# A change to a kernel

A Trainium2 kernel in Tile for eight cores. Each change is traced through the code before it is run; then its result is given, and at the end why.

## The inputs

From the reference program:

~~~python
kernel_name = 'mk_perceiver_d1_seqx_r2_171e0f'
~~~

The reference program's inputs, by name, type and shape, before any split over the cores:

~~~text
x: bfloat16 [16, 64, 512]
ctx_1024: bfloat16 [16, 1601, 512]
L0_xattn_Wq: bfloat16 [512, 512]
L0_xattn_Wk: bfloat16 [512, 512]
L0_xattn_Wv: bfloat16 [512, 512]
L0_xattn_Wp: bfloat16 [512, 512]
L0_xattn_bp: bfloat16 [512]
L0_attn_Wq: bfloat16 [512, 512]
L0_attn_bq: bfloat16 [512]
L0_attn_Wk: bfloat16 [512, 512]
L0_attn_bk: bfloat16 [512]
L0_attn_Wv: bfloat16 [512, 512]
L0_attn_bv: bfloat16 [512]
L0_attn_Wo: bfloat16 [512, 512]
L0_attn_bo: bfloat16 [512]
L0_ffn_W_fc: bfloat16 [2048, 512]
L0_ffn_W_proj: bfloat16 [512, 2048]
~~~

## The kernel

This version passes the check below.

~~~python
from fractions import Fraction
import ml_dtypes
import numpy as np
import concourse.bass as bass
from concourse import mybir
from concourse.kernels.custom_comms.operand import DstId, remote_transfer
from concourse.libnrt import CoreAddress, get_dma_mask_from_physical, logical_to_physical_core_id
from concourse.masks import make_identity
B3 = ("core_a", "core_b", "hbm")
BF = mybir.dt.bfloat16
F32 = mybir.dt.float32
AF = mybir.ActivationFunctionType
OP = mybir.AluOpType
NH, HD, D, NQ, NK, NB = 16, 32, 512, 64, 1601, 2
FF = 2048
EPS = 1e-5
SC = HD ** -0.5
def input_shard_spec():
    return {"x": (B3, None, None), "ctx_1024": (B3, None, None)}
def lif_thresholds(beta=Fraction(9, 10), thr=Fraction(1), steps=5):
    pieces = [(None, None, Fraction(0), Fraction(0), 0)]
    for _ in range(steps):
        new = []
        for lo, hi, a, c, n in pieces:
            cuts = [lo]
            if a > 0:
                t = (thr - c) / a
                if (lo is None or t > lo) and (hi is None or t < hi):
                    cuts.append(t)
            cuts.append(hi)
            for l, h in zip(cuts, cuts[1:]):
                fired = (a > 0 and l is not None and a * l + c >= thr) or (a == 0 and c > thr)
                a2, c2 = beta * a + 1, beta * c - (thr if fired else 0)
                t = (thr - c2) / a2
                if (l is None or t > l) and (h is None or t < h):
                    new.append((l, t, a2, c2, n))
                    new.append((t, h, a2, c2, n + 1))
                else:
                    new.append((l, h, a2, c2, n + (l is not None and a2 * l + c2 >= thr)))
        pieces = new
    out = []
    for (_, h, _, _, n), (l, _, _, _, m) in zip(pieces, pieces[1:]):
        assert h == l and m >= n
        out += [float(h)] * (m - n)
    assert len(out) == steps and pieces[0][4] == 0
    return out
def tables():
    bf = ml_dtypes.bfloat16
    bias = -(2.0 ** np.linspace(-4.0, -0.3, NH))[:, None] * np.arange(NQ)[None, :]
    E = np.repeat(np.exp(bias).reshape(2, 2, 4, NQ).transpose(1, 3, 0, 2).reshape(128, 8)[:, :, None], HD, axis=2).astype(bf)
    ind = np.zeros((4, 128), bf)
    ali = np.zeros((4, 4, 2, NQ), bf)
    for half in range(2):
        a = np.stack([np.stack([bias[4 * (2 * gh + half) + r] for gh in range(2)]) for r in range(4)]) / SC
        hi = a.astype(bf)
        ali[half], ali[2 + half] = hi, (a - hi.astype(np.float64)).astype(bf)
        ind[half, half * 64:half * 64 + 64] = ind[2 + half, half * 64:half * 64 + 64] = 1
    sel = np.zeros((128, 2, NQ), bf)
    for r in range(4):
        for gh in range(2):
            sel[32 * r + gh, gh, :] = 1
    return {"E": E, "ind": ind, "ali": ali, "sel": sel}
def kernel(tc, ins, outs):
    nc = tc.nc
    PS = bass.MemoryType.PSUM
    x, ctx = ins["x"], ins["ctx_1024"]
    cf = ctx.rearrange("b s d -> (b s) d")
    xf = x.rearrange("b s d -> (b s) d")
    taus = lif_thresholds()
    consts = tables()
    with (
        tc.tile_pool(name="w", bufs=1) as wp,
        tc.tile_pool(name="work", bufs=1) as wk,
        tc.tile_pool(name="pt", bufs=3) as ptp,
        tc.tile_pool(name="pm", bufs=3, space=PS) as pm,
        tc.tile_pool(name="pa", bufs=1, space=PS) as pa,
    ):
        nc.scalar.preload_act_table_set("natural_log_exp_and_others")
        def wload(name, shape=(128, 4, 512)):
            return wp.tile(list(shape), BF, name=name)
        yT = wload("yT", (128, 4, NB * NK + 14))
        ytail = wload("ytail", (128, 4, 16))
        x_all = wload("x_all", (128, 512))
        x_row = wload("x_row", (64, 2, 512))
        Wk, Wv, Wq, Wp = (wload(n) for n in ("Wk", "Wv", "Wq", "Wp"))
        aq, ak, av, ao = (wload(n) for n in ("aqT", "akT", "avT", "aoT"))
        fc = wload("fcT", (128, 4, FF))
        pj = wload("pjT", (128, 16, 512))
        bpr, bor = wload("bpr", (64, 512)), wload("bor", (64, 512))
        bq, bk, bv = (wload(n, (128, 4)) for n in ("bq", "bk", "bv"))
        E, ind, ali, sel = (wload(n, c.shape) for n, c in consts.items())
        def natural(w):
            return w.rearrange("(k p) e -> p k e", p=128)
        def tr(out, in_):
            nc.sync.dma_start_transpose(out=out, in_=in_)
        def ytr(a, b):
            tr(yT[:, :, a:b], cf[a:b, :])
        wk_in = natural(ins["L0_xattn_Wk"])
        nc.scalar.dma_start(out=Wk[:, :, 0:256], in_=wk_in[:, :, 0:256])
        ytr(0, 256)
        nc.scalar.dma_start(out=Wk[:, :, 256:512], in_=wk_in[:, :, 256:512])
        ytr(256, 512)
        nc.scalar.dma_start(out=x_all[:], in_=xf)
        nc.scalar.dma_start(out=Wv[:], in_=natural(ins["L0_xattn_Wv"]))
        ytr(512, 1024)
        nc.scalar.dma_start(out=Wq[:], in_=natural(ins["L0_xattn_Wq"]))
        for a, b in ((1024, 1616), (1616, 2128), (2128, 2640), (2640, 3200)):
            ytr(a, b)
        tr(ytail[:], cf[3186:3202, :])
        nc.gpsimd.tensor_copy(yT[:, :, 3200:3202], ytail[:, :, 14:16])
        nc.sync.dma_start(out=Wp[:], in_=natural(ins["L0_xattn_Wp"]))
        nc.sync.dma_start(out=x_row[:], in_=x.rearrange("b s d -> s b d"))
        nc.sync.dma_start(out=bpr[:], in_=ins["L0_xattn_bp"][:].partition_broadcast(64))
        nc.sync.dma_start(out=bor[:], in_=ins["L0_attn_bo"][:].partition_broadcast(64))
        for t, (n, c) in zip((E, ind, ali, sel), consts.items()):
            nc.sync.dma_start(out=t[:], in_=nc.inline_tensor(c, name="tbl_" + n)[:])
        with nc.allow_non_contiguous_dma(reason="small bias columns"):
            for t, n in ((bq, "bq"), (bk, "bk"), (bv, "bv")):
                nc.sync.dma_start(out=t[:], in_=ins["L0_attn_" + n].rearrange("(k p) -> p k", p=128))
        for t, n in ((aq, "Wq"), (ak, "Wk"), (av, "Wv"), (ao, "Wo")):
            tr(t[:], ins["L0_attn_" + n][:, :])
        for i in range(4):
            tr(fc[:, :, i * 512:(i + 1) * 512], ins["L0_ffn_W_fc"][i * 512:(i + 1) * 512, :])
        for i in range(4):
            tr(pj[:, i * 4:(i + 1) * 4, :], ins["L0_ffn_W_proj"][:, i * 512:(i + 1) * 512])
        ident = wload("ident", (128, 128))
        make_identity(nc, ident[:])
        ones = wload("ones", (128, 32))
        nc.gpsimd.memset(ones[:], 1.0)
        epsc = wp.tile([128, 1], F32, name="epsc")
        nc.gpsimd.memset(epsc[:], EPS)
        negm = wload("negm", (128, 4, 32))
        nc.gpsimd.memset(negm[:], 0.0)
        def mm(shape, dtype=F32, tag="mm"):
            return pm.tile(list(shape), dtype, tag=tag, name=tag)
        turn = [""]
        def wtile(shape, dtype, tag):
            tag = tag + turn[0]
            return wk.tile(list(shape), dtype, tag=tag, name=tag)
        def ln_apply_T(X, mv, n, tag, then=lambda: None):
            rs = wtile([n, 2], F32, "rs")
            nc.scalar.activation(rs[:, 0:1], mv[:, 1:2], AF.Ln, bias=epsc[:n, :])
            nc.scalar.activation(rs[:, 1:2], rs[:, 0:1], AF.Exp, scale=-0.5)
            xn = wtile([n, 512], BF, "xn" + tag)
            for c in range(2):
                nc.vector.tensor_scalar(xn[:, c * 256:(c + 1) * 256], X[c], mv[:, 0:1], rs[:, 1:2], OP.subtract, OP.mult)
            then()
            yield
            tp = mm([128, 4, n], BF)
            for k in range(4):
                nc.tensor.transpose(tp[:, k, :], xn[:, k * 128:(k + 1) * 128], ident[:n, :n])
            xT = wtile([128, 4, n], BF, "xT" + tag)
            nc.vector.tensor_copy(xT[:], tp[:])
            return xT
        def recip(out, in_, tag):
            l = wtile([128, 256], F32, tag)
            nc.scalar.activation(l[:], in_, AF.Ln)
            nc.scalar.activation(out, l[:], AF.Exp, scale=-1.0)
        KT = wload("KT", (128, 4, NK))
        V = wload("V", (128, 13, 512))
        QT = wload("QT", (128, 4, 128))
        res = wload("res", (128, 2, 256))
        def kproj(b, c):
            k0 = b * NK + c * 512
            k1 = min(k0 + 512, (b + 1) * NK)
            parts = [(k0, k1)] if b or c else [(0, 256), (256, 512)]
            for g2 in ((0, 1), (2, 3)):
                for a, e in parts:
                    for g in g2:
                        p = mm([128, 512])
                        for k in range(4):
                            nc.tensor.matmul(p[:, :e - a], lhsT=Wk[:, k, g * 128:(g + 1) * 128], rhs=yT[:, k, a:e], start=k == 0, stop=k == 3)
                        (nc.scalar.copy if g == 3 else nc.vector.tensor_copy)(KT[:, g, a - b * NK:e - b * NK], p[:, :e - a])
                        yield
        def vproj(b, t):
            k0 = b * NK + t * 128
            n = min(128, (b + 1) * NK - k0)
            p = mm([128, 512])
            for k in range(4):
                nc.tensor.matmul(p[:n, :], lhsT=yT[:, k, k0:k0 + n], rhs=Wv[:, k, :], start=k == 0, stop=k == 3)
            (nc.scalar.copy if t % 2 else nc.vector.tensor_copy)(V[:n, t, :], p[:n, :])
        def scores(b, ts):
            sc = pa.tile([128, 4, 512], F32, tag="sc", name="sc")
            for i, t in enumerate(ts):
                k0 = t * 128
                n = min(128, NK - k0)
                for g in range(4):
                    for r in range(4):
                        nc.tensor.matmul(sc[:n, r, i * 256 + g * 64:i * 256 + g * 64 + 64], lhsT=KT[r * 32:(r + 1) * 32, g, k0:k0 + n],
                                         rhs=QT[r * 32:(r + 1) * 32, g, b * 64:(b + 1) * 64], start=True, stop=True, tile_position=(r * 32, 0))
            n = min(128, NK - ts[0] * 128)
            pt = ptp.tile([128, 4, 512], BF, tag="pt", name="pt")
            w = 256 * len(ts)
            nc.scalar.activation(pt[:n, :, :w], sc[:n, :, :w], AF.Exp, scale=SC)
            if len(ts) == 1:
                return pt, pt
            ps = ptp.tile([128, 4, 256], BF, tag="ps", name="ps")
            nc.vector.tensor_add(ps[:], pt[:, :, 0:256], pt[:, :, 256:512])
            return pt, ps
        def pv(b, ts, pts, acc):
            pt, ps = pts
            for i, t in enumerate(ts):
                n = min(128, NK - t * 128)
                last = t == 12
                for g in range(4):
                    for r in range(4):
                        h = 4 * g + r
                        nc.tensor.matmul(acc[r * 32:(r + 1) * 32, g * 64:(g + 1) * 64], lhsT=V[:n, t, h * 32:(h + 1) * 32],
                                         rhs=pt[:n, r, i * 256 + g * 64:i * 256 + (g + 1) * 64], start=t == 0 and g == 0, stop=last,
                                         tile_position=(0, r * 32), skip_group_check=True)
            for r in range(4):
                nc.tensor.matmul(acc[r * 32:(r + 1) * 32, 256:512], lhsT=ones[:n, :], rhs=ps[:n, r, 0:256],
                                 start=False, stop=last, tile_position=(0, r * 32), skip_group_check=True)
        accs, fill = {}, []
        def xattn(b):
            pend = None
            for c in range(7):
                ts = [2 * c, 2 * c + 1] if c < 6 else [12]
                if b == 0 and c < 2:
                    yield from kproj(0, c)
                elif c % 2 == 0 and (b or c > 2):
                    yield from kproj(b, c // 2)
                if b == 0 and c == 0:
                    pro = prologue()
                    for t in range(4):
                        next(pro, None)
                        vproj(b, t)
                elif b or c > 1:
                    for t in ts:
                        vproj(b, t)
                        yield
                pt = scores(b, ts)
                if pend:
                    if b not in accs:
                        accs[b] = pa.tile([128, 512], F32, tag="acc", name="acc")
                    pv(b, *pend, accs[b])
                yield c == 6 or None
                pend = (ts, pt)
            pv(b, *pend, accs[b])
            yield
        bo2 = wp.tile([64, 512], F32, name="bo2")
        bvr = wload("bvr", (128, 4, 64))
        def prologue():
            st = wtile([128, 6], F32, "st")
            nc.vector.bn_stats(st[:], x_all[:])
            mv = wtile([128, 2], F32, "mv")
            nc.vector.bn_aggr(mv[:], st[:])
            xT = yield from ln_apply_T([x_all[:, 0:256], x_all[:, 256:512]], mv, 128, "a")
            yield
            p = mm([128, 4, 128])
            for g in range(4):
                for k in range(4):
                    nc.tensor.matmul(p[:, g, :], lhsT=Wq[:, k, g * 128:(g + 1) * 128], rhs=xT[:, k, :], start=k == 0, stop=k == 3)
            nc.vector.tensor_copy(QT[:], p[:])
            yield
        def side():
            nc.gpsimd.tensor_copy(bvr[:], bv[:].unsqueeze(2).to_broadcast([128, 4, 64]))
            p = mm([64, 512])
            for k in range(4):
                nc.tensor.matmul(p[:], lhsT=bvr[:, k, :], rhs=ao[:, k, :], start=k == 0, stop=k == 3)
            nc.vector.tensor_add(bo2[:], p[:], bor[:])
        def two_banks(n, w):
            t = pa.tile([128, 4, 512], F32, tag="sc", name="sc")
            return [t[:n, i, 0:w] for i in range(2)]
        def out_proj(aT, W, add, split, banks=None):
            w = 512 // split
            X = banks or [mm([64, w])[:] for _ in range(split)]
            st = wtile([64, split, 6], F32, "st2")
            for c in range(split):
                for i, a in enumerate(add):
                    nc.tensor.matmul(X[c], lhsT=ident[:64, :64], rhs=a[:, c * w:(c + 1) * w], start=i == 0, stop=False)
            yield
            for c in range(split):
                for g in range(4):
                    nc.tensor.matmul(X[c], lhsT=aT[:, g, :], rhs=W[:, g, c * w:(c + 1) * w], start=False, stop=g == 3)
                nc.vector.bn_stats(st[:, c, :], X[c])
            mv = wtile([64, 2], F32, "mv2")
            nc.vector.bn_aggr(mv[:], st[:].rearrange("p a b -> p (a b)"))
            return [X[c * split // 2][:, c * 256 % w:c * 256 % w + 256] for c in range(2)] + X, mv
        def v4(ap):
            return ap.rearrange("p (g q) -> p g q", g=4)
        def tail(b):
            acc = accs[b]
            aT = wtile([128, 4, 64], BF, "aT")
            rec = wtile([128, 256], F32, "rec")
            recip(rec[:], acc[:, 256:512], "lns")
            nc.vector.tensor_tensor(aT[:], v4(acc[:, 0:256]), v4(rec[:]), OP.mult)
            x1, mv = yield from out_proj(aT, Wp, [x_row[:, b, :], bpr[:]], 1)
            x1s = wtile([64, 512], F32, "x1s")
            x1h, x1l = (wtile([64, 512], BF, n) for n in ("x1h", "x1l"))
            n1 = yield from ln_apply_T(x1, mv, 64, "b", lambda: nc.scalar.copy(x1s[:], x1[2]))
            nc.gpsimd.tensor_add(x1s[:], x1s[:], bo2[:])
            nc.gpsimd.tensor_copy(x1h[:], x1s[:])
            nc.gpsimd.tensor_sub(x1l[:], x1s[:], x1h[:])
            yield
            qk = []
            for w, bias, nm in ((aq, bq, "q2"), (ak, bk, "k2")):
                p = mm([128, 4, 64])
                for g in range(4):
                    for k in range(4):
                        nc.tensor.matmul(p[:, g, :], lhsT=w[:, k, g * 128:(g + 1) * 128], rhs=n1[:, k, :], start=k == 0, stop=k == 3)
                t = wtile([128, 4, 64], BF, nm)
                nc.vector.tensor_tensor(t[:], p[:], bias[:].unsqueeze(2).to_broadcast([128, 4, 64]), OP.add)
                qk.append(t)
            yield
            sq = pa.tile([128, 4, 512], F32, tag="sc", name="sc")
            for r in range(4):
                nc.tensor.matmul(sq[:, r, 0:128], lhsT=ind[:], rhs=ali[:, r, :, :], start=True, stop=False, skip_group_check=True)
            for g in range(4):
                for r in range(4):
                    h0 = (g % 2) * 64
                    nc.tensor.matmul(sq[h0:h0 + 64, r, (g // 2) * 64:(g // 2) * 64 + 64], lhsT=qk[0][r * 32:(r + 1) * 32, g, :], rhs=qk[1][r * 32:(r + 1) * 32, g, :],
                                     start=False, stop=True, tile_position=(r * 32, h0), skip_group_check=True)
            nc.vector.tensor_reduce(negm[:, :, 0:2], sq[:, :, 0:128].rearrange("p r (c k) -> p r c k", c=2), mybir.AxisListType.X, OP.max, negate=True)
            p = mm([128, 256])
            for k in range(4):
                for b2 in range(2):
                    nc.tensor.matmul(p[b2 * 64:(b2 + 1) * 64, :], lhsT=n1[:, k, :], rhs=av[:, k, :].rearrange("p (a b e) -> p b a e", a=2, b=2)[:, b2],
                                     start=k == 0, stop=k == 3, tile_position=(0, b2 * 64), skip_group_check=True)
            v2 = wtile([128, 8, HD], BF, "v2")
            nc.vector.tensor_tensor(v2[:], p[:].rearrange("p (h d) -> p h d", h=8), E[:], OP.mult)
            yield
            mp = mm([128, 128], BF)
            nc.tensor.transpose(mp[:], negm[:].rearrange("p r c -> p (r c)"), ident[:])
            mT = wtile([128, 128], BF, "mT")
            nc.vector.tensor_copy(mT[:], mp[:])
            sc = pa.tile([128, 4, 512], F32, tag="sc", name="sc")
            hs = [(a, b2, r) for a in range(2) for b2 in range(2) for r in range(4)]
            for a, b2, r in hs:
                nc.tensor.matmul(sc[b2 * 64:(b2 + 1) * 64, r, a * 64:(a + 1) * 64], lhsT=qk[1][r * 32:(r + 1) * 32, 2 * a + b2, :], rhs=qk[0][r * 32:(r + 1) * 32, 2 * a + b2, :],
                                 start=a == 0, stop=False, tile_position=(r * 32, b2 * 64), skip_group_check=True)
            for a, b2, r in hs:
                nc.tensor.matmul(sc[b2 * 64:(b2 + 1) * 64, r, a * 64:(a + 1) * 64], lhsT=sel[r * 32:(r + 1) * 32, a, :], rhs=mT[r * 32:(r + 1) * 32, b2 * 64:(b2 + 1) * 64],
                                 start=False, stop=True, tile_position=(r * 32, b2 * 64), skip_group_check=True)
            p2 = wtile([128, 4, 128], BF, "p2")
            nc.scalar.activation(p2[:], sc[:, :, 0:128], AF.Exp, scale=SC)
            yield
            o = pa.tile([128, 4, 512], F32, tag="sc", name="sc")
            for bank, lhs in ((2, E), (0, v2)):
                for a, b2, r in hs:
                    nc.tensor.matmul(o[r * 32:(r + 1) * 32, bank + b2, a * 64:(a + 1) * 64], lhsT=lhs[b2 * 64:(b2 + 1) * 64, a * 4 + r, :], rhs=p2[b2 * 64:(b2 + 1) * 64, r, a * 64:(a + 1) * 64],
                                     start=True, stop=True, tile_position=(b2 * 64, r * 32), skip_group_check=True)
            oT = wtile([128, 4, 64], BF, "oT")
            rec = wtile([128, 2, 128], F32, "rec2")
            ln2 = wtile([128, 2, 128], F32, "ln2")
            nc.scalar.activation(ln2[:], o[:, 2:4, 0:128], AF.Ln)
            nc.scalar.activation(rec[:], ln2[:], AF.Exp, scale=-1.0)
            nc.vector.tensor_tensor(oT[:].rearrange("p (a b) q -> p b a q", a=2), o[:, 0:2, 0:128].rearrange("p b (a q) -> p b a q", a=2),
                                    rec[:].rearrange("p b (a q) -> p b a q", a=2), OP.mult)
            x2, mv = yield from out_proj(oT, ao, [x1h[:], x1l[:]], b + 1)
            x5 = wtile([128, 256], F32, "x5")
            n2 = yield from ln_apply_T(x2, mv, 64, "c", lambda: [nc.scalar.mul(x5[c * 64:(c + 1) * 64, :], x2[c], 5.0) for c in range(2)])
            yield
            hT = wtile([128, 16, 64], BF, "hT")
            ys = []
            def ffn1(f4):
                p = mm([128, 4, 64])
                for f in range(4):
                    ff = f4 * 4 + f
                    for k in range(4):
                        nc.tensor.matmul(p[:, f, :], lhsT=fc[:, k, ff * 128:(ff + 1) * 128], rhs=n2[:, k, :], start=k == 0, stop=k == 3)
                rl = wtile([128, 4, 64], F32, "rl")
                nc.scalar.activation(rl[:], p[:], AF.Relu)
                nc.vector.tensor_tensor(hT[:, f4 * 4:(f4 + 1) * 4, :], rl[:], p[:], OP.mult)
            def ffn2(f4):
                if f4 == 0:
                    if b == 0:
                        y0 = mm([128, 256])
                    ys.extend([y0[:, c * 128:(c + 1) * 128] for c in range(2)] if b == 0 else two_banks(128, 128))
                for c, y in enumerate(ys):
                    for f in range(f4 * 4, f4 * 4 + 4):
                        for hf in range(2):
                            c0 = hf * 256 + c * 128
                            nc.tensor.matmul(y[hf * 64:(hf + 1) * 64, :], lhsT=hT[:, f, :], rhs=pj[:, f, c0:c0 + 128], start=f == 0 and (b or c) == b, stop=f == 15,
                                             tile_position=(0, hf * 64), skip_group_check=True)
            for stage, f4 in ((ffn1, 0), (ffn1, 1), (ffn1, 2), (ffn2, 0), (ffn1, 3), (ffn2, 1), (ffn2, 2)):
                stage(f4)
                yield
            ffn2(3)
            for tau in taus:
                for c, y in enumerate(ys):
                    xs = x5[:, c * 128:(c + 1) * 128]
                    nc.vector.scalar_tensor_tensor(xs, y, tau, xs, OP.is_gt, OP.add)
            for c in range(2):
                nc.vector.tensor_scalar(res[:, b, c * 128:(c + 1) * 128], x5[:, c * 128:(c + 1) * 128], 0.2, None, OP.mult)
            yield
        warm = wload("warm", (128, 512))
        nc.vector.memset(warm[:], 0.0)
        every = wload("every", (128, 8, 512))
        nc.gpsimd.memset(every[:], 0.0)
        of = outs[0].rearrange("(r b) s (h c) -> h s r b c", b=2, h=2)
        def send(cc, b):
            slot = cc.sems[b]
            cs = slice(b * 256, (b + 1) * 256)
            for arm in tc.SwitchCoreId([mybir.EngineType.Pool], n=128):
                rank = arm.logical % 8
                phys = [logical_to_physical_core_id(arm.logical - rank + r, arm.node_id_4) for r in range(8)]
                if rank == 0:
                    nc.gpsimd.tensor_copy(every[:, 0, cs], res[:, b, :])
                    if b == 0:
                        cc.wait_entry_barrier(synchronizes=[every[:, 1:8, :]])
                    n = sum(get_dma_mask_from_physical(p, phys[0]).bit_count() for p in phys[1:])
                    cc.wait_inc(slot, n, acquire=[every[:, 1:8, cs]])
                else:
                    to = CoreAddress.from_physical(phys[0])
                    cc.remote_dma_fused([remote_transfer(
                        dst_ids=[DstId(rid=to.rid, pnc=to.pnc)], dma_engine_mask=get_dma_mask_from_physical(phys[rank], phys[0]),
                        remote_sem=slot.sem, src=res[:, b, :], dst=every[:, rank, cs])])
        def store(b):
            for h in range(2):
                nc.sync.dma_start(out=of[h, :, :, b, :], in_=every[h * 64:(h + 1) * 64, :, b * 256:(b + 1) * 256])
        PE = {mybir.EngineType.PE}
        with tc.manual_schedule(engines=PE):
            pw = mm([128, 512])
            for _ in range(8):
                nc.tensor.matmul(pw[:], lhsT=warm[:, 0:128], rhs=warm[:], start=True, stop=True)
            u0, u1 = xattn(0), xattn(1)
            for mark in u0:
                if mark:
                    break
            next(u1)
            next(u0)
            side()
            t0, t1 = tail(0), tail(1)
            def step(t, k):
                turn[0] = k
                more = next(t, False) is None
                turn[0] = ""
                return more
            for i, mark in enumerate(u1, 1):
                for _ in range([1, 4, 9, 10, 11, 13, 22, 24, 28].count(i)):
                    step(t0, "0")
                if mark:
                    break
            i = 0
            for k in ['0', 'e', '1', '0', '1', 'f', '0', '0', '0', '0', 'd3', '1', 'd4', '1', '0', '1', 'd2', '1', '0', 'd3', '1', 'd8', '1', 'd18', '1', 'd4', '1', '1', '1', '1']:
                if k in "01":
                    step((t0, t1)[int(k)], k)
                elif k == "e":
                    next(u1)
                elif k == "f":
                    fill.append(pa.tile([128, 512], F32, tag="acc", name="acc"))
                    nc.tensor.matmul(fill[0][:, 256:512], lhsT=warm[:, 0:128], rhs=warm[:, 0:256], start=True, stop=True, skip_group_check=True)
                else:
                    for _ in range(int(k[1:])):
                        nc.tensor.matmul(fill[0][:, 256:512], lhsT=warm[:, 0:128], rhs=warm[:, 0:256], start=False, stop=True, skip_group_check=True)
            while step(t0, "0"):
                pass
        with tc.collective(replica_groups=[list(range(8))], shared_outs=[every[:, 1:8, :]], sems=2) as cc:
            send(cc, 0)
            with tc.manual_schedule(engines=PE):
                while step(t1, "1"):
                    pass
            send(cc, 1)
        store(0)
        store(1)
~~~

## The check

Each version is built for the chip and then run in the instruction-level simulator with its race detector on. The run must end, and the outputs must be finite and agree with the reference within bounds. A version can fail by a data race, a semaphore race, a deadlock, NaN or inf, wrong values, a read of memory that it has not written, or a refusal by the build. The simulator fills memory that was never written with NaN and refuses most reads of bytes that still belong to an earlier tile. Tile gives a tile its slot at its first write; tiles of one tag take their slots in the order in which the code first writes them, while other ready work may be reordered; a deadlock over slots is found when the kernel is built.

## Change 1, to the kernel above

~~~diff
--- before.py
+++ after.py
@@ -15,6 +15,7 @@
 FF = 2048
 EPS = 1e-5
 SC = HD ** -0.5
+SUM_RANGE = 1e13
 def input_shard_spec():
     return {"x": (B3, None, None), "ctx_1024": (B3, None, None)}
 def lif_thresholds(beta=Fraction(9, 10), thr=Fraction(1), steps=5):
@@ -142,6 +143,7 @@
             nc.scalar.activation(rs[:, 0:1], mv[:, 1:2], AF.Ln, bias=epsc[:n, :])
             nc.scalar.activation(rs[:, 1:2], rs[:, 0:1], AF.Exp, scale=-0.5)
             xn = wtile([n, 512], BF, "xn" + tag)
+            live[tag] = xn
             for c in range(2):
                 nc.vector.tensor_scalar(xn[:, c * 256:(c + 1) * 256], X[c], mv[:, 0:1], rs[:, 1:2], OP.subtract, OP.mult)
             then()
@@ -179,7 +181,7 @@
             for k in range(4):
                 nc.tensor.matmul(p[:n, :], lhsT=yT[:, k, k0:k0 + n], rhs=Wv[:, k, :], start=k == 0, stop=k == 3)
             (nc.scalar.copy if t % 2 else nc.vector.tensor_copy)(V[:n, t, :], p[:n, :])
-        def scores(b, ts):
+        def scores(b, ts, shift=None):
             sc = pa.tile([128, 4, 512], F32, tag="sc", name="sc")
             for i, t in enumerate(ts):
                 k0 = t * 128
@@ -187,7 +189,10 @@
                 for g in range(4):
                     for r in range(4):
                         nc.tensor.matmul(sc[:n, r, i * 256 + g * 64:i * 256 + g * 64 + 64], lhsT=KT[r * 32:(r + 1) * 32, g, k0:k0 + n],
-                                         rhs=QT[r * 32:(r + 1) * 32, g, b * 64:(b + 1) * 64], start=True, stop=True, tile_position=(r * 32, 0))
+                                         rhs=QT[r * 32:(r + 1) * 32, g, b * 64:(b + 1) * 64], start=True, stop=shift is None, tile_position=(r * 32, 0))
+                        if shift:
+                            nc.tensor.matmul(sc[:n, r, i * 256 + g * 64:i * 256 + g * 64 + 64], lhsT=shift[0][r * 32:(r + 1) * 32, g, :n],
+                                             rhs=shift[1][r * 32:(r + 1) * 32, :], start=False, stop=True, tile_position=(r * 32, 0))
             n = min(128, NK - ts[0] * 128)
             pt = ptp.tile([128, 4, 512], BF, tag="pt", name="pt")
             w = 256 * len(ts)
@@ -211,7 +216,10 @@
             for r in range(4):
                 nc.tensor.matmul(acc[r * 32:(r + 1) * 32, 256:512], lhsT=ones[:n, :], rhs=ps[:n, r, 0:256],
                                  start=False, stop=last, tile_position=(0, r * 32), skip_group_check=True)
-        accs, fill = {}, []
+        accs, fill, live = {}, [], {}
+        bad = wp.tile([128, 1], BF, name="bad")
+        nc.gpsimd.memset(bad[:], 0.0)
+        flag = wp.tile([1, 1], mybir.dt.int32, name="flag")
         def xattn(b):
             pend = None
             for c in range(7):
@@ -238,6 +246,31 @@
                 pend = (ts, pt)
             pv(b, *pend, accs[b])
             yield
+        def xattn_max(b):
+            nm = wtile([64, 4, 32], BF, "nm")
+            nc.vector.memset(nm[:], 0.0)
+            part = wtile([64, 4], F32, "part")
+            for g in range(4):
+                for r in range(4):
+                    for j in range(4):
+                        w = min(512, NK - j * 512)
+                        p = mm([64, 512])
+                        nc.tensor.matmul(p[:, :w], lhsT=QT[r * 32:(r + 1) * 32, g, b * 64:(b + 1) * 64], rhs=KT[r * 32:(r + 1) * 32, g, j * 512:j * 512 + w],
+                                         start=True, stop=True, tile_position=(r * 32, 0))
+                        nc.vector.tensor_reduce(part[:, j:j + 1], p[:, :w], mybir.AxisListType.X, OP.max)
+                    nc.vector.tensor_reduce(nm[:, r, g:g + 1], part[:], mybir.AxisListType.X, OP.max, negate=True)
+            mp = mm([128, 64], BF)
+            nc.tensor.transpose(mp[:], nm[:].rearrange("q r c -> q (r c)"), ident[:64, :64])
+            mT = wtile([128, 64], BF, "nmT")
+            nc.vector.tensor_copy(mT[:], mp[:])
+            rows = wtile([128, 4], F32, "rows")
+            nc.vector.tensor_reduce(rows[:], ident[:].rearrange("p (r c) -> p c r", r=4)[:, 0:4, :], mybir.AxisListType.X, OP.add)
+            pick = wtile([128, 4, 128], BF, "pick")
+            nc.vector.tensor_copy(pick[:], rows[:].unsqueeze(2).to_broadcast([128, 4, 128]))
+            accs[b] = pa.tile([128, 512], F32, tag="acc", name="acc")
+            for c in range(7):
+                ts = [2 * c, 2 * c + 1] if c < 6 else [12]
+                pv(b, ts, scores(b, ts, (pick, mT)), accs[b])
         bo2 = wp.tile([64, 512], F32, name="bo2")
         bvr = wload("bvr", (128, 4, 64))
         def prologue():
@@ -279,12 +312,18 @@
             return [X[c * split // 2][:, c * 256 % w:c * 256 % w + 256] for c in range(2)] + X, mv
         def v4(ap):
             return ap.rearrange("p (g q) -> p g q", g=4)
-        def tail(b):
+        def tail(b, redo=False):
             acc = accs[b]
             aT = wtile([128, 4, 64], BF, "aT")
             rec = wtile([128, 256], F32, "rec")
             recip(rec[:], acc[:, 256:512], "lns")
             nc.vector.tensor_tensor(aT[:], v4(acc[:, 0:256]), v4(rec[:]), OP.mult)
+            if not redo:
+                ext = wtile([128, 2], F32, "ext")
+                nc.vector.tensor_reduce(ext[:, 0:1], acc[:, 256:512], mybir.AxisListType.X, OP.max)
+                nc.vector.tensor_reduce(ext[:, 1:2], acc[:, 256:512], mybir.AxisListType.X, OP.min)
+                nc.vector.scalar_tensor_tensor(bad[:], ext[:, 0:1], SUM_RANGE, bad[:], OP.is_gt, OP.add)
+                nc.vector.scalar_tensor_tensor(bad[:], ext[:, 1:2], 1.0 / SUM_RANGE, bad[:], OP.is_lt, OP.add)
             x1, mv = yield from out_proj(aT, Wp, [x_row[:, b, :], bpr[:]], 1)
             x1s = wtile([64, 512], F32, "x1s")
             x1h, x1l = (wtile([64, 512], BF, n) for n in ("x1h", "x1l"))
@@ -293,6 +332,10 @@
             nc.gpsimd.tensor_copy(x1h[:], x1s[:])
             nc.gpsimd.tensor_sub(x1l[:], x1s[:], x1h[:])
             yield
+            if b and not redo:
+                nbad = mm([1, 1])
+                nc.tensor.matmul(nbad[:], lhsT=bad[:], rhs=ones[:, 0:1], start=True, stop=True)
+                nc.vector.tensor_copy(flag[:], nbad[:])
             qk = []
             for w, bias, nm in ((aq, bq, "q2"), (ak, bk, "k2")):
                 p = mm([128, 4, 64])
@@ -349,6 +392,7 @@
                                     rec[:].rearrange("p b (a q) -> p b a q", a=2), OP.mult)
             x2, mv = yield from out_proj(oT, ao, [x1h[:], x1l[:]], b + 1)
             x5 = wtile([128, 256], F32, "x5")
+            live["x5"] = x5
             n2 = yield from ln_apply_T(x2, mv, 64, "c", lambda: [nc.scalar.mul(x5[c * 64:(c + 1) * 64, :], x2[c], 5.0) for c in range(2)])
             yield
             hT = wtile([128, 16, 64], BF, "hT")
@@ -432,23 +476,47 @@
                     step(t0, "0")
                 if mark:
                     break
-            i = 0
-            for k in ['0', 'e', '1', '0', '1', 'f', '0', '0', '0', '0', 'd3', '1', 'd4', '1', '0', '1', 'd2', '1', '0', 'd3', '1', 'd8', '1', 'd18', '1', 'd4', '1', '1', '1', '1']:
-                if k in "01":
-                    step((t0, t1)[int(k)], k)
-                elif k == "e":
-                    next(u1)
-                elif k == "f":
-                    fill.append(pa.tile([128, 512], F32, tag="acc", name="acc"))
+            def play(seq):
+                for k in seq:
+                    if k in "01":
+                        step((t0, t1)[int(k)], k)
+                    elif k == "e":
+                        next(u1)
+                    elif k == "f":
+                        fill.append(pa.tile([128, 512], F32, tag="acc", name="acc"))
+                        warmup(1)
+                    else:
+                        warmup(int(k[1:]))
+            def warmup(n):
+                for i in range(n):
                     nc.tensor.matmul(fill[0][:, 256:512], lhsT=warm[:, 0:128], rhs=warm[:, 0:256], start=True, stop=True, skip_group_check=True)
+            play(['0', 'e', '1', '0', '1', 'f', '0', '0', '0', '0', 'd3', '1', 'd4', '1', '0', '1', 'd2', '1', '0', 'd3', '1', 'd8', '1'])
+        unsafe = nc.values_load(flag[0:1, 0:1], min_val=0, max_val=512)
+        xn1, x51 = live["c"], live["x5"]
+        with tc.If(unsafe > 0):
+            turn[0] = "0"
+            for b in (1, 0):
+                if b == 0:
+                    for c in range(4):
+                        for _ in kproj(0, c):
+                            pass
+                    for t in range(13):
+                        vproj(0, t)
+                xattn_max(b)
+                t = tail(b, True)
+                if b:
+                    for _ in range(8):
+                        next(t)
+                    nc.vector.tensor_copy(xn1[:], live["c"][:])
+                    nc.vector.tensor_copy(x51[:], live["x5"][:])
                 else:
-                    for _ in range(int(k[1:])):
-                        nc.tensor.matmul(fill[0][:, 256:512], lhsT=warm[:, 0:128], rhs=warm[:, 0:256], start=False, stop=True, skip_group_check=True)
-            while step(t0, "0"):
-                pass
+                    for _ in t:
+                        pass
+            turn[0] = ""
         with tc.collective(replica_groups=[list(range(8))], shared_outs=[every[:, 1:8, :]], sems=2) as cc:
             send(cc, 0)
             with tc.manual_schedule(engines=PE):
+                play(['d18', '1', 'd4', '1', '1', '1', '1'])
                 while step(t1, "1"):
                     pass
             send(cc, 1)
~~~

### Trace

1. The hunks in order.
 - `SUM_RANGE = 1e13`: a constant.
 - `ln_apply_T`: `live[tag] = xn` keeps a handle; no instruction.
 - `scores`: gains `shift`, a second K=32 matmul per (g, r) into the same `sc` columns.
 - `accs, fill, live`; new tiles `bad` [128,1] bf16 (zeroed) and `flag` [1,1] int32 in pool `w`.
 - `xattn_max`: new tags `nm`, `part`, `nmT`, `rows`, `pick`; PSUM tags `mm`, `sc`, and a new `acc` tile.
 - `tail`: `redo`; `ext` and two updates of `bad`; for b=1 the matmul `nbad` and its copy to `flag`; `live["x5"]`.
 - Driver: `play` and `warmup`; the list cut before `'d18'`; warm-up matmuls take `start=True`; the `while step(t0, "0")` drain goes; `values_load`, a `tc.If` with the redo; the remaining list played inside the collective.

2. Is tail 0 complete without its drain? Yields of `tail`: one in the first `out_proj`, one in the first `ln_apply_T`, one after `x1l`, one after `qk`, one after `v2`, one after `p2` (6); `out_proj` (7), `ln_apply_T` (8), the bare yield (9), seven stages (16), the last after `res` (17). `xattn(1)` yields 7+3+7+3+7+3+6 = 36 times up to its mark. One is taken by `next(u1)`, so i runs 1 to 35 and all nine listed steps happen. The first list holds eight '0' entries. 9+8 = 17, so `res[:, 0, :]` is written. The drain had only resumed an ended body.

3. Where does tail 1 stand at the If? '1' occurs eight times before the cut, so t1 rests at yield 8, inside `ln_apply_T` with tag "c", after `then()`. The last writer of `live["c"]` and `live["x5"]` is t1's eighth step, since t0's eighth step is earlier in the list. So `xn1` and `x51` are t1's tiles. The redo takes eight `next(t)` calls and reaches the same yield. The copies have matching shapes, [64,512] and [128,256].

4. `flag`: who writes `bad` before `nbad`? The memset zeroes it, and both tails update it in their first step; `nbad` is in t1's fourth step. `lhsT=bad[:]` is 128x1 and `ones[:, 0:1]` 128x1, giving [1,1]. At most four is added per partition, so the sum is at most 512, which matches `max_val=512`. The `ext` reductions read columns 256:512 of `acc`, written by the `ones` matmuls on all 128 partitions. VectorE may read PSUM there.

5. `xattn_max` arithmetic. `nm` is zeroed, then `nm[:, r, g]` gets the negated maximum; its transpose has row 32r+g. `rows[p, c]` sums `ident` over the four groups, so it is 1 where p mod 32 equals c. `pick[..., g, :]` thus selects row 32r+g of `mT`, and the shift is subtracted per query. For j=3 the width is 1601-1536 = 65, as `w` gives. KT and V hold batch 1 when b=1 is redone first, and `kproj(0, c)` and `vproj(0, t)` rebuild batch 0. This closes.

6. `scores` with `shift=None`: `stop=shift is None` is True, as before. With shift the second matmul immediately follows its `start=True` partner, at the same columns, so no other group's start comes between them. That matters, because the Trainium skill's PSUM page says `first_mm` clears the bits of the whole bank in the quadrants written.

7. SBUF tags: the redo runs with `turn[0] = "0"`, so its `wtile` tags end in "0". Tail 0 is over by then, and t1's live tiles end in "1". No `wtile` slot held across the If is asked for inside it. The new tiles are small (`pick` 1 KiB per partition, the rest less).

8. PSUM tags: `mm` has three banks, `sc` is [128,4,512] fp32 or four banks with one slot, `acc` [128,512] fp32 or one bank with one slot. 3+4+1 = 8 banks, the whole of PSUM, so `acc` has exactly one slot. t1 at yield 8 holds no `mm` tile still to be read: both halves of `x2` were read by the `tensor_scalar` and the `mul` before the yield. No `sc` tile is held either; t1's `two_banks` comes later.

9. Who holds `acc` at the If? Tiles of that tag in code order: `accs[0]`, `accs[1]`, then `fill[0]` at 'f', first written by `warmup(1)`. After 'f' the first list writes it at d3, d4, d2, d3 and d8. Is that its last use? No: after the If, `play(['d18', '1', 'd4', ...])` runs `warmup(18)` and `warmup(4)`, both writing `fill[0][:, 256:512]`. No second 'f' is in that list, and `fill[0]` names the same tile.

10. Inside the If, `xattn_max(1)` executes `accs[b] = pa.tile([128, 512], F32, tag="acc", name="acc")`, whose first `pv` writes it. That tile needs the only slot, which is free only once every access of `fill[0]` is done, the 22 later matmuls included. `xattn_max(0)` asks for yet another `acc` after that.

11. Could those 22 matmuls be moved ahead of the If? They stand in a `tc.manual_schedule(engines=PE)` block, which holds PE to the written order: d18, then a step of t1, then d4. That first step transposes `xn`, the very tile the If writes by `nc.vector.tensor_copy(xn1[:], live["c"][:])`. So d4 follows a matmul that waits for the If. The If, scheduled as one unit, contains a write that waits for the release of `fill[0]`, hence for d4. The chain closes: If body → release of `fill[0]` → d4 → transposes of `xn1` → If body. Even hoisting d18 alone does not break it.

12. Does a false condition rescue it? The branch is scheduled and its slots assigned at build whichever way `unsafe` turns out, so small softmax sums in the test data do not remove the cycle.

13. The change to `start=True` in `warmup` makes each warm-up independent of the earlier contents, but leaves the same tile as its target, so it does not shorten that lifetime. The rest, `res` and `send(cc, 0)`, follows the If in data order: the redo writes `res[:, 0, :]` before the copy or transfer reads it.

14. Weighing: the arithmetic, step counts and SBUF tags hold. The one fault is the `acc` slot, kept by `fill[0]` across the If and demanded twice inside it. It does not depend on data or timing and should be met at build as a deadlock over slots, before any simulated instruction. The residual doubt is only whether the builder words it as another refusal.

Verdict before the run: it deadlocks (chance of passing: 6 in 100).

### Result

The version deadlocked.

~~~text
concourse.bass_interp.DeadlockException: Deadlock detected!
Tile acc_2430 (needed by I-2210, BassTileConditionalBlock from kernel.py::496) is waiting for a slot of tag 'acc' (without tag= or offset=, a tile's tag is its name) of pool 'pa' (bufs=1); all of that tag's slots are held by acc_1866.
If the tiles on a line above must be live at the same time, raise bufs= for their tag or give some of them another tag.
Core 0, ins I-4809, BassTileSwitchBlock from kernel.py::439 deadlocked waiting for instruction I-4804, InstTensorScalarPtr from kernel.py::429 to complete in instruction I-4809
Core 0, ins I-4809, BassTileSwitchBlock from kernel.py::439 deadlocked waiting for instruction I-4805, InstTensorScalarPtr from kernel.py::429 to complete in instruction I-4809
Core 0, ins I-4991, InstMatmult from kernel.py::153 deadlocked waiting for instruction I-3330, InstTensorCopy from kernel.py::510 to complete in instruction I-4991
Core 0, ins I-4991, InstMatmult from kernel.py::153 deadlocked waiting for instruction I-4727, InstMatmult from kernel.py::405 to start in instruction I-4991
Core 0, ins I-4992, InstMatmult from kernel.py::153 deadlocked waiting for instruction I-3330, InstTensorCopy from kernel.py::510 to complete in instruction I-4992
Core 0, ins I-4992, InstMatmult from kernel.py::153 deadlocked waiting for instruction I-4991, InstMatmult from kernel.py::153 to start in instruction I-4992
Core 0, ins I-4992, InstMatmult from kernel.py::153 deadlocked waiting for instruction I-4727, InstMatmult from kernel.py::405 to start in instruction I-4992
Core 0, ins I-4993, InstMatmult from kernel.py::153 deadlocked waiting for instruction I-4992, InstMatmult from kernel.py::153 to start in instruction I-4993
Core 0, ins I-4993, InstMatmult from kernel.py::153 deadlocked waiting f
~~~

## Trying a fix

Steps 9 to 11 found this fault. acc_2430, needed by the conditional block I-2210, wants the only `acc` slot, which acc_1866, the tile of `fill[0]`, keeps through d18 and d4. Transposes I-4991 to I-4993 wait on I-3330, the copy into `xn1` at line 510. The later warm-ups need their own tile, requested after the If.

~~~diff
--- before.py
+++ after.py
@@ -490,5 +490,5 @@
             def warmup(n):
                 for i in range(n):
-                    nc.tensor.matmul(fill[0][:, 256:512], lhsT=warm[:, 0:128], rhs=warm[:, 0:256], start=True, stop=True, skip_group_check=True)
+                    nc.tensor.matmul(fill[-1][:, 256:512], lhsT=warm[:, 0:128], rhs=warm[:, 0:256], start=True, stop=True, skip_group_check=True)
             play(['0', 'e', '1', '0', '1', 'f', '0', '0', '0', '0', 'd3', '1', 'd4', '1', '0', '1', 'd2', '1', '0', 'd3', '1', 'd8', '1'])
         unsafe = nc.values_load(flag[0:1, 0:1], min_val=0, max_val=512)
@@ -517,5 +517,5 @@
             send(cc, 0)
             with tc.manual_schedule(engines=PE):
-                play(['d18', '1', 'd4', '1', '1', '1', '1'])
+                play(['f', 'd18', '1', 'd4', '1', '1', '1', '1'])
                 while step(t1, "1"):
                     pass
~~~

The first fill tile now ends at d8, before the If. The two redo accumulators follow in order, and the second `f` requests a fourth kind of use only after them, so the single slot passes along without a cycle. PSUM stays at eight banks; one harmless warm-up matmul is added, with `start=True`. The remaining risk is a second fault inside or around the conditional block that the deadlock hid. Chance of passing: 79 in 100.

The patched version passed the check.

The pass confirms that a second fill tile, requested after the If, ends the slot deadlock; the patched version was not run on a chip. This cures the fault for the check and keeps the redo, at the price of one more warm-up matmul and of warm-ups that wait for the redo's accumulators. "Transposes I-4991 to I-4993 wait on I-3330": the printed lines say so of I-4991 and I-4992; I-4993 waits for I-4992. "a fourth kind of use": it is the sixth `acc` tile.

## Why change 1 failed

The rule that decides the case: tag `acc` in pool `pa` (`bufs=1`) has one slot, and a tile keeps it until its last access is done. The rule is Tile's, applied when the kernel is built, whether or not the branch would be taken.

In the passing kernel the same warm-up matmuls write `fill[0]`, but no later `acc` tile is asked for, so its long life held nobody up.

On a chip. The build stops while the instructions are being ordered, so no program exists and nothing reaches a chip.

The trace in hindsight. The forecast was right, and by the real cause. Steps 9 to 11 decided it.

One step is false. Step 3 says "t0's eighth step is earlier in the list"; t0 takes its eighth step at i=24 of the `u1` loop, before the play list starts. Its conclusion about `live["c"]` stands. The recounts agree: 36 yields of `xattn(1)`, 9+8 = 17 steps of t0, eight of t1, 22 later warm-up matmuls, 3+4+1 = 8 banks.

Step 14's doubt over wording is settled: a deadlock over slots was reported. Nothing printed here shows whether the run of the patched version took the branch with `unsafe` above zero, so the redo's values are not confirmed.

To carry over. When a block that takes a tile of a tag with one slot (`bufs=1`) is inserted into a sequence, check whether the earlier tile that holds the slot is still used after the block, and whether that use waits for the block.
